# A change to a kernel

A Trainium2 kernel in raw Bass. Each change is traced through the code before it is run; then its result is given, and at the end why.

## The inputs

From the reference program:

~~~python
kernel_name = 'mk_prb_d1_jaxref_r8_8e6943'
~~~

The reference program's inputs, by name, type and shape:

~~~text
L0_attn_x: float32 [2, 1024, 128]
L0_attn_wq: float32 [1024, 128]
L0_attn_w_kv_down: float32 [64, 128]
L0_attn_w_k_up: float32 [1024, 64]
L0_attn_w_v_up: float32 [1024, 64]
L0_attn_wo: float32 [128, 1024]
L0_ffn_gate_weight: float32 [16, 128]
L0_ffn_expert_up: float32 [16, 128, 64]
L0_ffn_expert_down: float32 [16, 64, 128]
L0_ffn_shared_up: float32 [128, 256]
L0_ffn_shared_down: float32 [256, 128]
~~~

## The kernel

This version passes the check below. Parts that the changes do not touch are left out, as marked.

~~~python
from contextlib import ExitStack
import numpy as np
import concourse.bass as bass
from concourse import mybir
f32 = mybir.dt.float32
f32r = mybir.dt.float32r
bf16 = mybir.dt.bfloat16
ALU = mybir.AluOpType
ACT = mybir.ActivationFunctionType
AX = mybir.AxisListType
P = 128
B, S, D = 2, 1024, 128
HEADS, HD, LAT = 16, 64, 64
TILES = B * S // P
QB = S // P
QUADS = HEADS // 4
UNITS = B * QUADS
HALF = HD // 2
E, EI, SI = 16, 64, 256
CH = (E * EI + SI) // P
ECH = E * EI // P
GROUPS, TOPG, TOPK = 4, 2, 4
SCALING = 2.5
EPS = 1e-5
# ... lines 25 to 31 stand in the diff
def chunks_of(m):
    return 2 if step_of(m)[1] >= 4 else 1
CHUNKS = sum(chunks_of(m) for m in range(STEPS))
SECONDS = sum(chunks_of(m) - 1 for m in range(STEPS))
def chunks_before(m):
    return m // STEPS * CHUNKS + sum(chunks_of(n) for n in range(m % STEPS))
def seconds_before(m):
# ... lines 39 to 53 stand in the diff
    ctx = ExitStack()
    with ctx:
        def sb(name, shape, dt, into=ctx):
            return into.enter_context(nc.sbuf_tensor(name, shape, dt))
        def sem(name):
            return ctx.enter_context(nc.semaphore(name))
        acc = sb("acc", [P, TILES, P], f32)
        rope = sb("rope", [P, 2, S], f32)
        xT = sb("xT", [P, B * S], f32)
        lT = sb("lT", [P, B * S], f32r)
        wqT = sb("wqT", [P, 2 * QUADS, P], f32)
        wkT = sb("wkT", [P, 2 * QUADS, 2, P], f32r)
        wq_now = sb("wq_now", [P, 2, P], f32)
        wk_now = sb("wk_now", [P, 2, 2, P], f32r)
        lat = sb("lat", [P, TILES, LAT], f32)
        lat_now = [sb(f"lat_now{p}", [P, QB, LAT], f32) for p in range(2)]
        mix = sb("mix", [P, HEADS // 2, P], f32)
        ident = sb("ident", [P, P], f32)
# ... lines 72 to 79 stand in the diff
        early = ExitStack()
        with early:
            hid = sb("hid", [P, CH, TB], f32, early)
# ... lines 83 to 85 left out
            cT = sb("cT", [P, B * S], bf16, early)
# ... lines 87 to 89 left out
            wq_raw = sb("wq_raw", [P, 2 * QUADS, D], f32, early)
            wk_raw = sb("wk_raw", [P, 2 * QUADS, 2, LAT], f32, early)
# ... lines 92 to 102 left out
            stats = sb("stats", [P, TILES, 6], f32, early)
            mv = sb("mv", [P, TILES, 2], f32, early)
            std = sb("std", [P, 4, TILES], f32, early)
# ... lines 106 to 119 stand in the diff
            return weights.rearrange("p (g t) (h j) -> p t g h j", t=2, h=4)[:, t]
        in_ident, in_consts, in_small, in_wq, in_wk, in_wv, in_rope, in_exp = map(
            sem, "in_ident in_consts in_small in_wq in_wk in_wv in_rope in_exp".split())
        in_x = [sem("in_x0"), sem("in_x1")]
        zeroed, ln_var, ln_std, ln_done, dve_own = map(sem, "zeroed ln_var ln_std ln_done dve_own".split())
        consts_cast, first_pe, first_act, first_dve = map(sem, "consts_cast first_pe first_act first_dve".split())
        sig_exp, comb_done, combT_pe, combT_done = map(sem, "sig_exp comb_done combT_pe combT_done".split())
        up_pe, silu_act, gated, down_pe, down_added, hid_free = map(
            sem, "up_pe silu_act gated down_pe down_added hid_free".split())
        s_ready, max_ready, exp_done, rden_ready, p_ready = map(
            sem, "s_ready max_ready exp_done rden_ready p_ready".split())
        pt_ready, copied_act, copied_dve, pv_done, o_free = map(
            sem, "pt_ready copied_act copied_dve pv_done o_free".split())
        x_ready, x_free, prod_ready, turned_ready, hi_ready, lo_ready = map(
            sem, "x_ready x_free prod_ready turned_ready hi_ready lo_ready".split())
        in_stage, stored, divide_begun = sem("in_stage"), sem("stored"), sem("divide_begun")
        in_lat = [sem("in_lat0"), sem("in_lat1")]
        in_q = [sem("in_q0"), sem("in_q1")]
        in_k = [sem("in_k0"), sem("in_k1")]
        block = ctx.enter_context(nc.Block())
        @block.sync
        def _(sp):
            x_tiles = x.rearrange("b (i p) d -> p (b i) d", p=P)
            for half in range(2):
                tiles = slice(QB * half, QB * half + QB)
                sp.dma_start(acc[:, tiles, :], x_tiles[:, tiles, :]).then_inc(in_x[half], 16)
            for twice in range(2):
                sp.dma_start(wk_raw[:, :, twice, :], w_kup.rearrange("(c p) l -> p c l", p=P)).then_inc(in_wk, 16)
            sp.dma_start(lower[:], c_lower).then_inc(in_consts, 16)
            sp.dma_start(mask_raw[:], c_mask).then_inc(in_consts, 16)
            sp.dma_start(sel_raw[:], c_sel).then_inc(in_consts, 16)
            sp.dma_start(down[:, 0:ECH, :], e_down.rearrange("(c f) i h -> (f i) c h", f=2)).then_inc(in_exp, 16)
            sp.dma_start(down[:, ECH:, :], s_down.rearrange("(c p) h -> p c h", p=P)).then_inc(in_exp, 16)
            def stage_weights(n):
                g = n % QUADS
                sp.dma_start(wq_now[:], wqT[:, bass.ds(2 * g, 2), :]).then_inc(in_stage, 16)
                sp.dma_start(wk_now[:].bitcast(f32), wkT[:, bass.ds(2 * g, 2), :, :].bitcast(f32)).then_inc(in_stage, 16)
            def stage_latent(n, p):
                b = (n // QUADS) % B
                sp.dma_start(lat_now[p][:], lat[:, bass.ds(QB * b, QB), :]).then_inc(in_lat[p], 16)
            def stack_q(p):
                for a in range(2):
                    src = roped[HALF * (2 * p + a):HALF * (2 * p + a) + HALF, 0]
                    for h in range(2):
                        for t in range(2):
                            at = HD * h + HALF * t
                            sp.dma_start(qs[2 * p + a][at:at + HALF, :].bitcast(f32),
                                         src[:, h, t, :].bitcast(f32)).then_inc(in_q[p], 16)
            def stack_k(p):
                for a in range(2):
                    src = roped[HALF * (2 * p + a):HALF * (2 * p + a) + HALF, 1]
                    for h, dst in ((0, kh), (1, kl)):
                        for twice in range(2):
                            for t in range(2):
                                at = HD * twice + HALF * t
                                sp.dma_start(dst[2 * p + a][at:at + HALF, :].bitcast(f32),
                                             src[:, h, t, :].bitcast(f32)).then_inc(in_k[p], 16)
            sp.wait_ge(first_act, FIRST_ACT_LAT)
            sp.wait_ge(first_dve, FIRST_DVE_WK)
# ... lines 179 to 210 stand in the diff
        def _(pe):
            def done(ins):
                ins.then_inc(first_pe, 1)
            pe.wait_ge(in_ident, 16)
            pe.wait_ge(in_small, 16 * 3)
            nc.tensor.transpose(ps[:, 0, 0:P], wd_raw[:], ident[:])
            done(nc.tensor.transpose(ps[:, 0, P:P + E], gate_raw[:], ident[0:E, 0:E]))
            pe.wait_ge(in_wq, 16)
            for half in range(2):
                for c in range(4):
                    last = nc.tensor.transpose(ps[:, 1 + half, c * P:(c + 1) * P], wq_raw[:, 4 * half + c, :], ident[:])
                done(last)
            pe.wait_ge(in_wk, 16 * 2)
            for half in range(2):
                for c in range(4):
                    last = nc.tensor.transpose(ps[:, 3 + half, c * P:(c + 1) * P],
# ... lines 227 to 229 left out
            for half in range(2):
                for c in range(4):
                    last = nc.tensor.transpose(ps[:, 5 + half, c * P:(c + 1) * P], wo_raw[:, 4 * half + c, :], ident[:])
                done(last)
            for b, bank in enumerate((7, 0, 1, 2)):
# ... lines 235 to 242 left out
            for i in range(TILES):
                last = nc.tensor.matmul(ps[:, 3, i * E:(i + 1) * E], xT[:, i * P:(i + 1) * P], gateT[:],
# ... lines 245 to 247 left out
            for c in range(4):
                done(nc.tensor.matmul(ps[:, 4 + c, :], wdT[:], xT[:, c * TB:(c + 1) * TB], start=True, stop=True))
            for half in range(2):
                for i in range(QB):
                    last = nc.tensor.matmul(ps[:, half, i * LAT:(i + 1) * LAT],
                                            xT[:, (QB * half + i) * P:(QB * half + i + 1) * P], wdT[:, 0:LAT],
                                            start=True, stop=True)
                done(last)
            for half in range(2):
                if half:
                    pe.wait_ge(first_act, 12)
                for c in range(4):
                    for a in range(2):
                        rows = slice(HD * a, HD * a + HD)
                        last = nc.tensor.matmul(ps[rows, 2 + half, c * P:(c + 1) * P], wv_raw[rows, 4 * half + c, :],
                                                woT[rows, 4 * half + c, :], start=True, stop=True)
# ... lines 264 to 274 stand in the diff
            pe.wait_ge(consts_cast, 3)
            pe.wait_ge(in_exp, 64)
            pe.wait_ge(in_stage, 32)
            pe.wait_ge(comb_done, 1)
            for i in range(TILES):
                bank = ps[:, 2 + i // 8, :].bitcast(bf16)
                last = nc.tensor.transpose(bank[:, i % 8 * P:(i % 8 + 1) * P], comb3[:, i, :], identb[:])
            last.then_inc(combT_pe, 1)
            pe.wait_ge(combT_done, 1)
            with pe.Fori(0, PASSES) as w:
                for k in range(PASS_CH + DOWN_LAG):
                    if k < PASS_CH:
                        c = k % CH
                        cols = bass.ds(w * (2 * TB) + k // CH * TB, TB)
# ... lines 289 to 293 left out
                        last = nc.tensor.matmul(ps[:, k % 2, :], up[:, c * P:(c + 1) * P], xT[:, cols],
                                                start=True, stop=True)
                        if c < ECH:
# ... lines 297 to 307 stand in the diff
                        if c < ECH:
                            pe.wait_ge(gated, w * (2 * ECH) + gated_upto(d))
                        else:
                            pe.wait_ge(silu_act, w * PASS_CH + d + 1)
                        for i in range(TB // P):
                            last = nc.tensor.matmul(ps[:, 4 + d // CH, i * P:(i + 1) * P],
# ... lines 314 to 329 stand in the diff
                    if lo <= i * P < hi:
                        nc.tensor.matmul(out_ps[:, i * P:(i + 1) * P], identb[:], maskb[:], start=False, stop=False)
                    last = nc.tensor.matmul(out_ps[:, lo:hi], q, kl[n][:, lo:hi], start=False, stop=True)
                last.then_inc(s_ready, 1)
            def transposes(m, u, probs_count):
                _, i, _ = step_of(m)
                pe.wait_ge(p_ready, probs_count)
                for x_ in range(chunks_of(m)):
                    k = chunks_before(m) + x_ - 2
                    if k >= 0:
                        by, base, per = copier_of(k)
                        pe.wait_ge(copied_dve if by else copied_act, u * per + base)
                    for kb in range(4 * x_, min(4 * x_ + 4, i + 1)):
                        bank = PT0 + (chunks_before(m) + x_) % 2
                        last = nc.tensor.transpose(ps[:, bank, kb % 4 * P:(kb % 4 + 1) * P],
                                                   probs[:, m % 4, kb * P:(kb + 1) * P], ident[:])
                    last.then_inc(pt_ready, 1)
            def products(m, u):
                p, i, _ = step_of(m)
# ... lines 349 to 408 stand in the diff
                return nc.scalar.activation(dst, src, ACT.Copy, scale=scale)
            def copied(ins):
                ins.then_inc(first_act, 1)
            def bank4(bank):
                return ps[:, bank, :].rearrange("p (c n) -> p c n", c=4)
# ... lines 414 to 427 left out
            copy(wdT[:], ps[:, 0, 0:P])
            copied(copy(gateT[:], ps[:, 0, P:P + E]))
# ... lines 430 to 434 left out
            for half in range(2):
                act.wait_ge(first_pe, 4 + half)
                for t in range(2):
                    last = copy(quad_rows(wkT[:, 4 * half:4 * half + 4, 0, :], t), halves(3 + half, t))
                copied(last)
            for half in range(2):
                act.wait_ge(first_pe, 6 + half)
                copied(copy(woT[:, 4 * half:4 * half + 4, :], bank4(5 + half)))
            for b, bank in enumerate((7, 0, 1, 2)):
                act.wait_ge(first_pe, 8 + b)
                copied(copy(xT[:, b * TB:(b + 1) * TB], ps[:, bank, :]))
            act.wait_ge(first_pe, 12)
            copied(nc.scalar.activation(route[:, 0, :], ps[:, 3, 0:TILES * E], ACT.Exp, scale=-1.0))
            for c in range(4):
                act.wait_ge(first_pe, 13 + c)
                copied(copy(lT[:, c * TB:(c + 1) * TB], ps[:, 4 + c, :]))
            for half in range(2):
                act.wait_ge(first_pe, 17 + half)
                copied(copy(lat[:, QB * half:QB * half + QB, :],
                            ps[:, half, :].rearrange("p (i l) -> p i l", l=LAT)))
            for half in range(2):
                act.wait_ge(first_pe, 19 + half)
                copied(copy(mix[:, 4 * half:4 * half + 4, :], bank4(2 + half)))
            act.wait_ge(combT_pe, 1)
# ... lines 459 to 483 stand in the diff
                width = min(4, step_of(m)[1] + 1) * P
# ... lines 485 to 514 stand in the diff
            def then(ins):
                own[0] += 1
                ins.then_inc(dve_own, 1)
                dve.wait_ge(dve_own, own[0])
            for i in range(TILES):
                if i % QB == 0:
                    dve.wait_ge(in_x[i // QB], 16)
                last = nc.vector.bn_stats(stats[:, i, :], acc[:, i, :])
# ... lines 523 to 526 left out
            nc.vector.tensor_scalar(std[:, 0, :], mv[:, :, 1], EPS, None, ALU.add).then_inc(ln_var, 1)
            dve.wait_ge(ln_std, 1)
            then(nc.vector.reciprocal(std[:, 2, :], std[:, 1, :]))
            then(nc.vector.tensor_tensor(std[:, 3, :], std[:, 0, :], std[:, 2, :], ALU.mult))
            then(nc.vector.tensor_tensor(std[:, 2, :], std[:, 1, :], std[:, 3, :], ALU.add))
            then(nc.vector.tensor_scalar(std[:, 3, :], std[:, 2, :], 0.5, None, ALU.mult))
            then(nc.vector.reciprocal(std[:, 0, :], std[:, 3, :]))
            for i in range(TILES):
                nc.vector.tensor_scalar(xn[:, i, :], acc[:, i, :], mv[:, i, 0:1], std[:, 0, i:i + 1],
                                        ALU.subtract, ALU.mult).then_inc(ln_done, 1)
            for half in range(2):
                dve.wait_ge(first_act, 4 + half)
                for t in range(2):
                    hi = quad_rows(wkT[:, 4 * half:4 * half + 4, 0, :].bitcast(f32), t)
                    last = nc.vector.tensor_tensor(quad_rows(wkT[:, 4 * half:4 * half + 4, 1, :], t),
                                                   halves(3 + half, t), hi, ALU.subtract)
# ... lines 543 to 551 stand in the diff
                                               roped[:, tensor, 0, :, cols].bitcast(f32), ALU.subtract)
            dve.wait_ge(first_act, 12)
            G = TILES * GROUPS
            r_ = [route[:, n, :] for n in range(8)]
            then(nc.vector.tensor_scalar(r_[1], r_[0], 1.0, None, ALU.add))
# ... lines 557 to 569 left out
            then(nc.vector.tensor_tensor(gsum, first, second, ALU.add))
# ... lines 571 to 593 left out
            dve.wait_ge(zeroed, 1)
# ... lines 595 to 598 left out
            shift, at = 1, 0
            while shift < E:
                then(nc.vector.tensor_tensor(prefix[:, 1 - at, :, PAD:], prefix[:, at, :, PAD:],
                                             prefix[:, at, :, PAD - shift:PAD + E - shift], ALU.add))
                shift, at = 2 * shift, 1 - at
# ... lines 604 to 613 left out
            then(nc.vector.tensor_tensor(r_[7].rearrange("p (t e) -> p t e", e=E), chosen,
                                         r_[6][:, 0:TILES].unsqueeze(2).broadcast_to([P, TILES, E]), ALU.mult))
            then(nc.vector.tensor_scalar(r_[0], r_[7], SCALING, None, ALU.mult))
            rest = r_[0]
            for part in range(3):
# ... lines 619 to 622 left out
                else:
                    then(nc.vector.tensor_copy(to, left))
                    nxt = r_[1 + part]
                    then(nc.vector.tensor_tensor(nxt.rearrange("p (t e) -> p t e", e=E), left, to, ALU.subtract))
                    rest = nxt
            def add_down(w, block_):
                dve.wait_ge(down_pe, w * PASS_CH + (block_ + 1) * CH)
                rows = acc[:, bass.ds(w * (2 * TB // P) + block_ * (TB // P), TB // P), :]
                nc.vector.tensor_tensor(rows, rows, ps[:, 4 + block_, :].rearrange("p (c n) -> p c n", c=4),
                                        ALU.add).then_inc(down_added, 1)
            for c in range(4):
                dve.wait_ge(first_act, 13 + c)
                rows, cols = slice(LAT, 2 * LAT), slice(c * TB, (c + 1) * TB)
                nc.vector.tensor_tensor(lT[rows, cols], ps[rows, 4 + c, :], lT[rows, cols].bitcast(f32),
# ... lines 637 to 663 stand in the diff
                nc.vector.reciprocal(rden[:, m % 4:m % 4 + 1], den[:, m % 4:m % 4 + 1]).then_inc(rden_ready, 1)
            def copy_second(m, count):
                width = (step_of(m)[1] + 1 - 4) * P
                bank = PT0 + (chunks_before(m) + 1) % 2
# ... lines 668 to 712 stand in the diff
            nc.gpsimd.memset(prefix[:, :, :, 0:PAD], 0.0).then_inc(zeroed, 1)
            pool.wait_ge(in_ident, 16)
            nc.gpsimd.tensor_copy(identb[:], ident[:]).then_inc(consts_cast, 1)
# ... lines 716 to 733 stand in the diff
                pool.sem_inc(divide_begun)
# ... lines 735 to 754 stand in the diff
def copier_of(k):
    unit, k = k // CHUNKS, k % CHUNKS
    m = n = 0
    while n + chunks_of(m) <= k:
        n += chunks_of(m)
        m += 1
    if k - n:
        return 1, unit * SECONDS + seconds_before(m) + 1, SECONDS
    return 0, unit * STEPS + m + 1, STEPS
def kernel(L0_attn_x, L0_attn_wq, L0_attn_w_kv_down, L0_attn_w_k_up, L0_attn_w_v_up, L0_attn_wo,
           L0_ffn_gate_weight, L0_ffn_expert_up, L0_ffn_expert_down, L0_ffn_shared_up, L0_ffn_shared_down):
    import concourse.bacc as bacc
    from concourse.bass_utils import run_bass_kernel_spmd
    inv_freq = (np.float32(1.0) / np.float32(10000.0) ** (np.arange(0, HD, 2, dtype=np.float32) / np.float32(HD)))
    angle = (np.arange(S, dtype=np.float32)[None, :] * inv_freq[:, None]).astype(np.float32)
    rope = np.stack([np.cos(angle), np.sin(angle)], 1).astype(np.float32)
# ... lines 771 to 786 left out
    for name in list(arrays):
        a = np.ascontiguousarray(arrays[name])
        arrays[name] = a
        args.append(nc.dram_tensor(name, a.shape, mybir.dt.from_np(a.dtype), kind="ExternalInput").ap())
# ... lines 791 to 794 left out
~~~

## The check

Each version is built for the chip and then run in the instruction-level simulator with its race detector on. The run must end, and the outputs must be finite and agree with the reference within bounds. A version can fail by a data race, a semaphore race, a deadlock, NaN or inf, wrong values, a read of memory that it has not written, or a refusal by the build. The simulator fills memory that was never written with NaN and refuses most reads of bytes that still belong to an earlier tile.

## Change 1, to the kernel above

~~~diff
--- before.py
+++ after.py
@@ -25,7 +25,7 @@
 TB = 512
 LONG, SHORT = [7, 6, 5, 4], [0, 1, 2, 3]
 STEPS = 4 * QB
-S_AHEAD, T_AHEAD = 5, 2
+S_AHEAD, E_AHEAD, T_AHEAD = 5, 4, 2
 def step_of(m):
     m %= STEPS
     return m // (2 * QB), (SHORT if m % 2 else LONG)[m % (2 * QB) // 4], m % 4 // 2
@@ -39,15 +39,25 @@
     return m // STEPS * SECONDS + sum(chunks_of(n) - 1 for n in range(m % STEPS))
 def gated_upto(k):
     return k // CH * ECH + min(k % CH + 1, ECH)
-def half_of(s):
-    return slice(s % 2 * TB, s % 2 * TB + TB)
-BANK_USES = [(0, "R", 0), (1, "R", 1), (3, "R", 2), (4, "R", 3), (6, "R", 4), (7, "R", 5), (9, "R", 6), (10, "R", 7),
-             (12, "O", (1, 0)), (14, "O", (1, 1)), (18, "O", (0, 0)), (20, "O", (0, 1))]
+O_AFTER = 5
+R_AT = list(range(16))
+ADD_AT = [2 * z + 2 for z in range(8)]
+HI_AT = [2 * z + 3 for z in range(8)]
+LO_AT = [2 * z + 4 for z in range(8)]
+QW = S // 4
+PIECES, PROJECTIONS = 8, 8
+def quarter(z):
+    return slice(z % 4 * QW, z % 4 * QW + QW)
+BANK_USES = sorted([(at, "R", r) for r, at in enumerate(R_AT)] +
+                   [((4 * n + O_AFTER) % STEPS, "O", n) for n in range(PROJECTIONS)],
+                   key=lambda use: (use[0], use[1] == "R", use[2]))
 USES = len(BANK_USES)
-ADD_AT, HI_AT, LO_AT = [(2, 3), (5, 6), (8, 9), (11, 12)], [4, 7, 10, 13], [5, 8, 11, 14]
+LAST_R = max(n for n, use in enumerate(BANK_USES) if use[1] == "R")
+FIRST_USES = 2 * PIECES
 PAD = E // 2
 PASSES, PASS_CH, DOWN_LAG = B * S // (2 * TB), 2 * CH, 2
-EARLY_ROTARY = [(0, 0), (2, 1), (5, 4), (8, 5)]
+EARLY_PIECES = PIECES // PASSES
+EARLY_AT = [3 * n // 2 for n in range(2 * EARLY_PIECES)]
 Q_STACK_DMAS, K_STACK_DMAS = 2 * 4, 2 * 8
 def block_kernel(nc, x, wq, w_down, w_kup, w_vup, wo, gate, e_up, e_down, s_up, s_down,
                  c_rope, c_ident, c_mask, c_sel, c_lower, out):
@@ -72,8 +82,8 @@
         identb = sb("identb", [P, P], bf16)
         maskb = sb("maskb", [P, P], bf16)
         roped = sb("roped", [P, 2, 2, 2, S], f32r)
-        prod = sb("prod", [P, 2, 4, TB], f32)
-        turned = sb("turned", [P, 2, 2, TB], f32)
+        prod = sb("prod", [P, 2, 4, QW], f32)
+        turned = sb("turned", [P, 2, 2, QW], f32)
         negmax = sb("negmax", [P, 4], f32)
         den = sb("den", [P, 4], f32)
         rden = sb("rden", [P, 4], f32)
@@ -106,14 +116,20 @@
             route = sb("route", [P, 8, TILES * E], f32, early)
         probs = sb("probs", [P, 4, S], f32)
         probsT = sb("probsT", [P, 2, 2, S], f32)
-        oT = [sb("oT0", [P, S], f32), None]
+        oT = sb("oT", [P, 4, P], f32)
+        sb("spare", [P, S - 4 * P], f32)
         qs = [sb(f"qs{n}", [P, S], f32r) for n in range(4)]
         kh = [sb(f"kh{n}", [P, S], f32r) for n in range(4)]
         kl = [sb(f"kl{n}", [P, S], f32r) for n in range(4)]
-        oT[1] = sb("oT1", [P, S], f32)
         ps = ctx.enter_context(nc.psum_tensor("ps", [P, 8, TB], f32))
-        sco = [ps[:, 0:2, :].rearrange("p a n -> p (a n)"), ps[:, 2:4, :].rearrange("p a n -> p (a n)")]
-        PT0, OBANK, XBANK = 4, 6, 7
+        two = [ps[:, n:n + 2, :].rearrange("p a n -> p (a n)") for n in (0, 3)]
+        sco = [two[0], ps[:, 2, :], two[1], ps[:, 2, :]]
+        PT0, OBANK = 5, 7
+        xbank = ps[:, OBANK, 2 * P:4 * P]
+        def early_group(n):
+            return n // 4 * PIECES + n % 2
+        def early_cols(w, piece):
+            return bass.ds(w * (2 * QW) + piece % 2 * QW, QW)
         def halves(bank, t):
             return ps[:, bank, :].rearrange("p (g h t j) -> p t g h j", g=2, h=4, t=2)[:, t]
         def quad_rows(weights, t):
@@ -179,32 +195,32 @@
             stage_weights(0)
             for p in range(2):
                 stage_latent(0, p)
-            sp.wait_ge(x_ready, 8)
+            sp.wait_ge(x_ready, FIRST_USES)
             stage_weights(1)
             sp.wait_ge(combT_pe, 1)
             sp.wait_ge(consts_cast, 3)
             sp.wait_ge(first_pe, FIRST_JOBS)
-            sp.wait_ge(lo_ready, 4)
+            sp.wait_ge(lo_ready, PIECES)
             for p in range(2):
                 stack_q(p)
                 stack_k(p)
             with sp.Fori(0, UNITS) as u:
                 n = u + 1
-                sp.wait_ge(lo_ready, u * 4 + 6)
+                sp.wait_ge(lo_ready, u * PIECES + PIECES + 4)
                 sp.wait_ge(s_ready, u * STEPS + 16)
                 stack_q(0)
-                sp.wait_ge(x_ready, u * USES + 8 + 8)
+                sp.wait_ge(x_ready, u * USES + FIRST_USES + LAST_R + 1)
                 stage_weights(n + 1)
                 sp.wait_ge(pv_done, u * 16 + 8)
                 stage_latent(n, 0)
-                sp.wait_ge(lo_ready, u * 4 + 8)
+                sp.wait_ge(lo_ready, u * PIECES + 2 * PIECES)
                 stack_k(0)
                 sp.wait_ge(s_ready, u * STEPS + 32)
                 stack_q(1)
                 stack_k(1)
                 sp.wait_ge(pv_done, u * 16 + 16)
                 stage_latent(n, 1)
-            sp.wait_ge(x_free, UNITS * USES + 8 + 2)
+            sp.wait_ge(x_free, UNITS * USES + FIRST_USES + 1)
             sp.dma_start(out.rearrange("b (i p) d -> p (b i) d", p=P), acc[:]).then_inc(stored, 16)
             sp.wait_ge(stored, 16)
         @block.tensor
@@ -264,11 +280,11 @@
                 done(last)
             def rotary_product(r, cols):
                 t = r % 2
-                if r < 4:
-                    last = nc.tensor.matmul(ps[:, XBANK, :], wq_now[:, t, :], xT[:, cols], start=True, stop=True)
+                if r < 2 * PIECES // 2:
+                    last = nc.tensor.matmul(xbank, wq_now[:, t, :], xT[:, cols], start=True, stop=True)
                 else:
-                    nc.tensor.matmul(ps[:, XBANK, :], wk_now[:, t, 0, :], lT[:, cols], start=True, stop=False)
-                    last = nc.tensor.matmul(ps[:, XBANK, :], wk_now[:, t, 1, :], lT[:, cols], start=False, stop=True)
+                    nc.tensor.matmul(xbank, wk_now[:, t, 0, :], lT[:, cols], start=True, stop=False)
+                    last = nc.tensor.matmul(xbank, wk_now[:, t, 1, :], lT[:, cols], start=False, stop=True)
                 last.then_inc(x_ready, 1)
             pe.wait_ge(first_act, 20)
             pe.wait_ge(first_dve, 6)
@@ -297,11 +313,11 @@
                             last = nc.tensor.matmul(ps[:, 2 + k % 2, :], sel[:, c, :], cT[:, cols],
                                                     start=True, stop=True)
                         last.then_inc(up_pe, 1)
-                    for r_at, r in EARLY_ROTARY:
-                        if r_at == k:
-                            if r != EARLY_ROTARY[0][1]:
-                                pe.wait_ge(x_free, w * 4 + EARLY_ROTARY.index((r_at, r)))
-                            rotary_product(r, bass.ds(w * TB, TB))
+                    for n, at in enumerate(EARLY_AT):
+                        if at == k:
+                            if n:
+                                pe.wait_ge(x_free, w * len(EARLY_AT) + n)
+                            rotary_product(early_group(n), early_cols(w, n // 2))
                     d = k - DOWN_LAG
                     if d >= 0:
                         c = d % CH
@@ -314,16 +330,15 @@
                                                     hid[:, c, i * P:(i + 1) * P], down[:, c, :],
                                                     start=(c == 0 and i == 0), stop=(c == CH - 1 and i == TB // P - 1))
                         last.then_inc(down_pe, 1)
-                pe.wait_ge(x_free, w * 4 + 4)
+                pe.wait_ge(x_free, w * len(EARLY_AT) + len(EARLY_AT))
                 pe.wait_ge(down_added, w * 2 + 2)
             def scores(m, count):
                 p, i, a = step_of(m)
-                if m == 0 or m >= 2:
-                    if count is not None:
-                        pe.wait_ge(exp_done, count)
+                if count is not None:
+                    pe.wait_ge(exp_done, count)
                 n, width = 2 * p + a, (i + 1) * P
                 q = qs[n][:, i * P:(i + 1) * P]
-                out_ps = sco[m % 2]
+                out_ps = sco[m % 4]
                 for lo in range(0, width, TB):
                     hi = min(lo + TB, max(width, lo + 2 * P))
                     nc.tensor.matmul(out_ps[:, lo:hi], q, kh[n][:, lo:hi], start=True, stop=False)
@@ -349,60 +364,59 @@
                 k = m // 4 * 2 + m % 2
                 if k % 8 == 0:
                     pe.wait_ge(in_lat[p], u * 16 + 16)
-                pe.wait_ge(o_free, u * 16 + k + 1)
+                pe.wait_ge(o_free, u * 16 + max(k, 1))
                 pe.wait_ge(copied_act, u * STEPS + m + 1)
                 pe.wait_ge(copied_dve, u * SECONDS + seconds_before(m + 1))
                 for kb in range(i + 1):
                     for a in range(2):
-                        last = nc.tensor.matmul(ps[HD * a:HD * a + HD, OBANK, 0:P], lat_now[p][:, kb, :],
+                        last = nc.tensor.matmul(ps[HD * a:HD * a + HD, OBANK, k % 2 * P:k % 2 * P + P], lat_now[p][:, kb, :],
                                                 probsT[:, m % 2, a, kb * P:(kb + 1) * P],
                                                 start=(kb == 0), stop=(kb == i))
                 last.then_inc(pv_done, 1)
-            def project(p, half, m0, use):
+            def project(n, m0, use, outputs):
                 pe.wait_ge(x_free, use)
-                for c in range(4):
-                    i = 4 * half + c
-                    last = nc.tensor.matmul(ps[:, XBANK, c * P:(c + 1) * P], oT[p][:, i * P:(i + 1) * P],
+                pe.wait_ge(o_free, outputs)
+                for c in range(2):
+                    last = nc.tensor.matmul(xbank[:, c * P:(c + 1) * P], oT[:, (2 * n + 1 - c) % 4, :],
                                             mix[:, m0, :], start=True, stop=True)
                 last.then_inc(x_ready, 1)
-            for m in range(S_AHEAD):
-                if m == 0:
-                    pe.wait_ge(in_q[0], 16 * Q_STACK_DMAS)
-                    pe.wait_ge(in_k[0], 16 * K_STACK_DMAS)
-                scores(m, m - 1 if m >= 2 else None)
-                if m >= S_AHEAD - T_AHEAD:
-                    transposes(m - (S_AHEAD - T_AHEAD), 0, m - (S_AHEAD - T_AHEAD) + 1)
+            def bank_use(idx, u):
+                _, kind, arg = BANK_USES[idx]
+                use = u * USES + FIRST_USES + idx
+                if kind == "R":
+                    if arg == 0:
+                        pe.wait_ge(in_stage, u * 32 + 64)
+                    pe.wait_ge(x_free, use)
+                    rotary_product(arg, bass.ds((u + 1) // QUADS % B * S + arg // 2 % 4 * QW, QW))
+                elif 4 * arg + O_AFTER < STEPS:
+                    project(arg, u % QUADS * 2 + arg // 4, use, u * 16 + 2 * arg + 3)
+                else:
+                    project(arg, (u + QUADS - 1) % QUADS * 2 + arg // 4, use, u * 16 + 2 * arg + 3 - 16)
+            pe.wait_ge(in_q[0], 16 * Q_STACK_DMAS)
+            pe.wait_ge(in_k[0], 16 * K_STACK_DMAS)
+            for j in range(-S_AHEAD, 0):
+                m, t = j + S_AHEAD, j + T_AHEAD
+                if t >= 0:
+                    transposes(t, 0, t + 1)
+                scores(m, {3: 2, 4: 1}.get(m))
             with pe.Fori(0, UNITS) as u:
                 for j in range(STEPS):
-                    m = j + S_AHEAD
-                    if j % 4 >= 2:
-                        products(j, u)
+                    m, t = j + S_AHEAD, j + T_AHEAD
+                    uses = [idx for idx, use in enumerate(BANK_USES) if use[0] == j]
                     if m % 16 == 0:
                         p, later = step_of(m)[0], m // STEPS
                         pe.wait_ge(in_q[p], u * (16 * Q_STACK_DMAS) + 16 * Q_STACK_DMAS * (1 + later))
                         pe.wait_ge(in_k[p], u * (16 * K_STACK_DMAS) + 16 * K_STACK_DMAS * (1 + later))
-                    scores(m, u * STEPS + m - 1)
-                    transposes(j + T_AHEAD, u, u * STEPS + j + T_AHEAD + 1)
-                    if j == 0:
-                        pe.wait_ge(o_free, u * 16 + 1)
-                    for idx, (at, kind, arg) in enumerate(BANK_USES):
-                        if at != j:
-                            continue
-                        use = u * USES + 8 + idx
-                        if kind == "R":
-                            if arg == 0:
-                                pe.wait_ge(in_stage, u * 32 + 64)
-                            pe.wait_ge(x_free, use)
-                            rotary_product(arg, bass.ds((u + 1) // QUADS % B * S + arg % 4 // 2 * TB, TB))
-                        elif arg[0]:
-                            project(1, arg[1], (u + QUADS - 1) % QUADS * 2 + 1, use)
-                        else:
-                            if arg[1] == 0:
-                                pe.wait_ge(o_free, u * 16 + 9)
-                            project(0, arg[1], u % QUADS * 2, use)
-            pe.wait_ge(o_free, 16 * UNITS + 1)
-            for half in range(2):
-                project(1, half, 2 * QUADS - 1, UNITS * USES + 8 + half)
+                    if j % 2:
+                        scores(m, u * STEPS + m - 3)
+                        products(j + 1 if j % 4 == 1 else j, u)
+                        transposes(t, u, u * STEPS + t + 1)
+                    else:
+                        scores(m, u * STEPS + m - 1)
+                        transposes(t, u, u * STEPS + t + 1)
+                    for idx in uses:
+                        bank_use(idx, u)
+            project(PROJECTIONS - 1, 2 * QUADS - 1, UNITS * USES + FIRST_USES, 16 * UNITS + 1)
         @block.scalar
         def _(act):
             def copy(dst, src, scale=1.0):
@@ -459,25 +473,24 @@
             for half in range(2):
                 last = copy(cT[:, half * S:(half + 1) * S], ps[:, 2 + half, :].bitcast(bf16))
             last.then_inc(combT_done, 1)
-            def high(s, cols):
-                return copy(roped[:, s // 2, 0, :, cols], turned[:, s % 2, :, :])
-            def high_early(s, cols):
-                return copy(roped[:, s, 0, :, cols], turned[:, s, :, :])
+            def high(z, cols):
+                return copy(roped[:, z // 4, 0, :, cols], turned[:, z % 2, :, :])
             with act.Fori(0, PASSES) as w:
                 for k in range(PASS_CH):
                     act.wait_ge(up_pe, w * PASS_CH + k + 1)
                     if k >= CH:
                         act.wait_ge(down_pe, w * PASS_CH + k - CH + 1)
                     nc.scalar.activation(hid[:, k % CH, :], ps[:, k % 2, :], ACT.Silu).then_inc(silu_act, 1)
-                    for s in range(2):
-                        if k == EARLY_ROTARY[2 * s + 1][0] + 3:
-                            act.wait_ge(turned_ready, w * 2 + s + 1)
-                            high_early(s, bass.ds(w * TB, TB)).then_inc(hi_ready, 1)
+                    for n in range(EARLY_PIECES):
+                        if k == EARLY_AT[2 * n + 1] + 2:
+                            act.wait_ge(turned_ready, w * EARLY_PIECES + n + 1)
+                            nc.scalar.activation(roped[:, n // 2, 0, :, early_cols(w, n)], turned[:, n % 2, :, :],
+                                                 ACT.Copy).then_inc(hi_ready, 1)
                 act.wait_ge(down_pe, w * PASS_CH + PASS_CH)
             def softmax_exp(m, count):
                 width = (step_of(m)[1] + 1) * P
                 act.wait_ge(max_ready, count)
-                nc.scalar.activation(probs[:, m % 4, 0:width], sco[m % 2][:, 0:width], ACT.Exp,
+                nc.scalar.activation(probs[:, m % 4, 0:width], sco[m % 4][:, 0:width], ACT.Exp,
                                      bias=negmax[:, m % 4:m % 4 + 1],
                                      accum_out=den[:, m % 4:m % 4 + 1]).then_inc(exp_done, 1)
             def copy_first(m, count):
@@ -485,30 +498,25 @@
                 act.wait_ge(pt_ready, count)
                 bank = PT0 + chunks_before(m) % 2
                 copy(probsT[:, m % 2, m % 4 // 2, 0:width], ps[:, bank, 0:width]).then_inc(copied_act, 1)
-            act.sem_inc(o_free)
-            for m in range(S_AHEAD):
-                softmax_exp(m, m + 1)
-                if m >= S_AHEAD - T_AHEAD:
-                    t = m - (S_AHEAD - T_AHEAD)
-                    copy_first(t, chunks_before(t) + 1)
+            for j in range(-E_AHEAD, 0):
+                softmax_exp(j + E_AHEAD, j + E_AHEAD + 1)
+                if j + T_AHEAD >= 0:
+                    copy_first(j + T_AHEAD, chunks_before(j + T_AHEAD) + 1)
             with act.Fori(0, UNITS) as u:
                 for j in range(STEPS):
-                    if j % 4 >= 2:
-                        p, i, _ = step_of(j)
-                        act.wait_ge(pv_done, u * 16 + j // 4 * 2 + j % 2 + 1)
-                        copy(oT[p][:, i * P:(i + 1) * P], ps[:, OBANK, 0:P]).then_inc(o_free, 1)
-                    if j % 2 == 0:
-                        softmax_exp(j + S_AHEAD, u * STEPS + j + S_AHEAD + 1)
+                    softmax_exp(j + E_AHEAD, u * STEPS + j + E_AHEAD + 1)
+                    if j % 2:
+                        k = j // 2
+                        act.wait_ge(pv_done, u * 16 + k + 1)
+                        copy(oT[:, k % 4, :], ps[:, OBANK, k % 2 * P:k % 2 * P + P]).then_inc(o_free, 1)
                     copy_first(j + T_AHEAD, u * CHUNKS + chunks_before(j + T_AHEAD) + 1)
-                    if j % 2:
-                        softmax_exp(j + S_AHEAD, u * STEPS + j + S_AHEAD + 1)
-                    for s in range(4):
-                        if HI_AT[s] == j:
-                            act.wait_ge(turned_ready, u * 4 + 4 + s + 1)
-                            if s == 0:
+                    for z in range(PIECES):
+                        if HI_AT[z] == j:
+                            act.wait_ge(turned_ready, u * PIECES + PIECES + z + 1)
+                            if z == 0:
                                 act.wait_ge(in_q[1], u * (16 * Q_STACK_DMAS) + 16 * Q_STACK_DMAS)
                                 act.wait_ge(in_k[1], u * (16 * K_STACK_DMAS) + 16 * K_STACK_DMAS)
-                            high(s, half_of(s)).then_inc(hi_ready, 1)
+                            high(z, quarter(z)).then_inc(hi_ready, 1)
         @block.vector
         def _(dve):
             own = [0]
@@ -543,9 +551,8 @@
                 last.then_inc(first_dve, 1)
             cos, sin = rope[:, 0, :], rope[:, 1, :]
             def turn(slot, t, cols):
-                src = ps[:, XBANK, :]
-                nc.vector.tensor_tensor(prod[:, slot, 2 * t + 0, :], src, (sin if t else cos)[:, cols], ALU.mult)
-                return nc.vector.tensor_tensor(prod[:, slot, 2 * t + 1, :], src, (cos if t else sin)[:, cols],
+                nc.vector.tensor_tensor(prod[:, slot, 2 * t + 0, :], xbank, (sin if t else cos)[:, cols], ALU.mult)
+                return nc.vector.tensor_tensor(prod[:, slot, 2 * t + 1, :], xbank, (cos if t else sin)[:, cols],
                                                ALU.mult)
             def low(tensor, slot, cols):
                 return nc.vector.tensor_tensor(roped[:, tensor, 1, :, cols], turned[:, slot, :, :],
@@ -637,27 +644,28 @@
                                         ALU.subtract).then_inc(first_dve, 1)
             dve.wait_ge(in_rope, 16)
             with dve.Fori(0, PASSES) as w:
-                half = bass.ds(w * TB, TB)
                 for k in range(PASS_CH):
                     if k % CH < ECH:
                         dve.wait_ge(silu_act, w * PASS_CH + k + 1)
                         nc.vector.tensor_tensor(hid[:, k % CH, :], hid[:, k % CH, :], ps[:, 2 + k % 2, :],
                                                 ALU.mult).then_inc(gated, 1)
-                    for n, (r_at, r) in enumerate(EARLY_ROTARY):
-                        if r_at == k:
-                            dve.wait_ge(x_ready, w * 4 + n + 1)
-                            turn(n // 2, n % 2, half).then_inc(x_free, 1)
-                    for s in range(2):
-                        if k == EARLY_ROTARY[2 * s + 1][0] + 4:
-                            dve.wait_ge(hi_ready, w * 2 + s + 1)
-                            low(s, s, half).then_inc(lo_ready, 1)
+                    for n, at in enumerate(EARLY_AT):
+                        if at == k:
+                            dve.wait_ge(x_ready, w * len(EARLY_AT) + n + 1)
+                            if n % 2 == 0 and n >= 4:
+                                dve.wait_ge(turned_ready, w * EARLY_PIECES + n // 2 - 1)
+                            turn(n // 2 % 2, n % 2, early_cols(w, n // 2)).then_inc(x_free, 1)
+                    for n in range(EARLY_PIECES):
+                        if k == EARLY_AT[2 * n + 1] + 3:
+                            dve.wait_ge(hi_ready, w * EARLY_PIECES + n + 1)
+                            low(n // 2, n % 2, early_cols(w, n)).then_inc(lo_ready, 1)
                     if k == CH + DOWN_LAG:
                         add_down(w, 0)
                 add_down(w, 1)
             def row_max(m, count):
                 width = (step_of(m)[1] + 1) * P
                 dve.wait_ge(s_ready, count)
-                nc.vector.tensor_reduce(negmax[:, m % 4:m % 4 + 1], sco[m % 2][:, 0:width], AX.X, ALU.max,
+                nc.vector.tensor_reduce(negmax[:, m % 4:m % 4 + 1], sco[m % 4][:, 0:width], AX.X, ALU.max,
                                         negate=True).then_inc(max_ready, 1)
             def row_rden(m, count):
                 dve.wait_ge(exp_done, count)
@@ -668,45 +676,50 @@
                 dve.wait_ge(pt_ready, count)
                 nc.vector.tensor_copy(probsT[:, m % 2, m % 4 // 2, TB:TB + width],
                                       ps[:, bank, 0:width]).then_inc(copied_dve, 1)
-            def add_projected(use, tile0):
+            def add_projected(use, n, batch):
+                lower_i, gap = SHORT[n % 4], LONG[n % 4] - SHORT[n % 4]
                 dve.wait_ge(x_ready, use)
-                rows = acc[:, bass.ds(tile0, 4), :]
-                nc.vector.tensor_tensor(rows, rows, ps[:, XBANK, :].rearrange("p (c n) -> p c n", c=4),
+                rows = acc[:, bass.ds(batch * QB + lower_i, 2, step=gap), :]
+                nc.vector.tensor_tensor(rows, rows, xbank.rearrange("p (c n) -> p c n", c=2),
                                         ALU.add).then_inc(x_free, 1)
-            for m in range(S_AHEAD):
+            def bank_use(idx, u):
+                _, kind, arg = BANK_USES[idx]
+                use = u * USES + FIRST_USES + idx + 1
+                if kind == "R":
+                    z, t = arg // 2, arg % 2
+                    if t == 0:
+                        dve.wait_ge(turned_ready, u * PIECES + PIECES + z - 1)
+                    dve.wait_ge(x_ready, use)
+                    turn(z % 2, t, quarter(z)).then_inc(x_free, 1)
+                elif 4 * arg + O_AFTER < STEPS:
+                    add_projected(use, arg, u // QUADS)
+                else:
+                    add_projected(use, arg, u // (QUADS + 1))
+            for j in range(-S_AHEAD, 0):
+                m, e, t = j + S_AHEAD, j + E_AHEAD, j + T_AHEAD
+                if t >= 0 and chunks_of(t) == 2:
+                    copy_second(t, chunks_before(t) + 2)
+                if e >= 0:
+                    row_rden(e, e + 1)
                 row_max(m, m + 1)
-                if m >= 1:
-                    row_rden(m - 1, m)
-                if m >= S_AHEAD - T_AHEAD:
-                    t = m - (S_AHEAD - T_AHEAD)
-                    if chunks_of(t) == 2:
-                        copy_second(t, chunks_before(t) + 2)
             with dve.Fori(0, UNITS) as u:
                 for j in range(STEPS):
+                    m, e, t = j + S_AHEAD, j + E_AHEAD, j + T_AHEAD
                     if j % 2:
-                        row_rden(j + S_AHEAD - 1, u * STEPS + j + S_AHEAD)
-                    row_max(j + S_AHEAD, u * STEPS + j + S_AHEAD + 1)
-                    if j % 2 == 0:
-                        row_rden(j + S_AHEAD - 1, u * STEPS + j + S_AHEAD)
-                    if chunks_of(j + T_AHEAD) == 2:
-                        copy_second(j + T_AHEAD, u * CHUNKS + chunks_before(j + T_AHEAD) + 2)
-                    for idx, (at, kind, arg) in enumerate(BANK_USES):
-                        if at != j:
-                            continue
-                        use = u * USES + 8 + idx + 1
-                        if kind == "R":
-                            dve.wait_ge(x_ready, use)
-                            turn(arg // 2 % 2, arg % 2, half_of(arg // 2)).then_inc(x_free, 1)
-                        elif arg[0]:
-                            add_projected(use, u // (QUADS + 1) * QB + 4 * arg[1])
-                        else:
-                            add_projected(use, u // QUADS * QB + 4 * arg[1])
-                    for s in range(4):
-                        if LO_AT[s] == j:
-                            dve.wait_ge(hi_ready, u * 4 + 4 + s + 1)
-                            low(s // 2, s % 2, half_of(s)).then_inc(lo_ready, 1)
-            for half in range(2):
-                add_projected(UNITS * USES + 8 + half + 1, (B - 1) * QB + 4 * half)
+                        row_rden(e, u * STEPS + e + 1)
+                        row_max(m, u * STEPS + m + 1)
+                    else:
+                        row_max(m, u * STEPS + m + 1)
+                        row_rden(e, u * STEPS + e + 1)
+                        copy_second(t, u * CHUNKS + chunks_before(t) + 2)
+                    for idx, use in enumerate(BANK_USES):
+                        if use[0] == j:
+                            bank_use(idx, u)
+                    for z in range(PIECES):
+                        if LO_AT[z] == j:
+                            dve.wait_ge(hi_ready, u * PIECES + PIECES + z + 1)
+                            low(z // 4, z % 2, quarter(z)).then_inc(lo_ready, 1)
+            add_projected(UNITS * USES + FIRST_USES + 1, PROJECTIONS - 1, B - 1)
         @block.gpsimd
         def _(pool):
             nc.gpsimd.memset(comb3[:], 0.0)
@@ -716,18 +729,17 @@
             pool.wait_ge(in_consts, 16 * 3)
             nc.gpsimd.tensor_copy(maskb[:], mask_raw[:]).then_inc(consts_cast, 1)
             nc.gpsimd.tensor_copy(sel[:].rearrange("p c n -> p (c n)"), sel_raw[:]).then_inc(consts_cast, 1)
-            def rotate_a(s):
-                return nc.gpsimd.tensor_tensor(turned[:, s % 2, 0, :], prod[:, s % 2, 0, :], prod[:, s % 2, 2, :],
-                                               ALU.subtract)
-            def rotate_b(s):
-                return nc.gpsimd.tensor_tensor(turned[:, s % 2, 1, :], prod[:, s % 2, 3, :], prod[:, s % 2, 1, :],
-                                               ALU.add)
+            def rotate(slot):
+                nc.gpsimd.tensor_tensor(turned[:, slot, 0, :], prod[:, slot, 0, :], prod[:, slot, 2, :], ALU.subtract)
+                nc.gpsimd.tensor_tensor(turned[:, slot, 1, :], prod[:, slot, 3, :], prod[:, slot, 1, :],
+                                        ALU.add).then_inc(turned_ready, 1)
             with pool.Fori(0, PASSES) as w:
-                for s in range(2):
-                    pool.wait_ge(x_free, w * 4 + 2 * s + 2)
-                    rotate_a(s)
-                    rotate_b(s).then_inc(turned_ready, 1)
-                pool.wait_ge(lo_ready, w * 2 + 2)
+                for n in range(EARLY_PIECES):
+                    pool.wait_ge(x_free, w * len(EARLY_AT) + 2 * n + 2)
+                    if n >= 2:
+                        pool.wait_ge(lo_ready, w * EARLY_PIECES + n - 1)
+                    rotate(n % 2)
+                pool.wait_ge(lo_ready, w * EARLY_PIECES + EARLY_PIECES)
             def divide(m, count):
                 width = (step_of(m)[1] + 1) * P
                 pool.wait_ge(rden_ready, count)
@@ -735,20 +747,19 @@
                 row = probs[:, m % 4, 0:width]
                 nc.gpsimd.tensor_scalar(row, row, rden[:, m % 4:m % 4 + 1], 1.0, ALU.mult, ALU.mult)\
                     .then_inc(p_ready, 1)
-            pool.wait_ge(combT_pe, 1)
-            nc.gpsimd.memset(oT[1][:], 0.0).then_inc(zeroed, 1)
-            for m in range(S_AHEAD - 1):
+            pool.wait_ge(down_added, B * S // TB)
+            nc.gpsimd.memset(oT[:], 0.0).then_inc(o_free, 1)
+            for m in range(E_AHEAD):
                 divide(m, m + 1)
             with pool.Fori(0, UNITS) as u:
                 for j in range(STEPS):
-                    divide(j + S_AHEAD - 1, u * STEPS + j + S_AHEAD)
-                    for s in range(4):
-                        if ADD_AT[s][0] == j:
-                            upto = [i for i, (_, kind, arg) in enumerate(BANK_USES) if kind == "R" and arg == 2 * s + 1]
-                            pool.wait_ge(x_free, u * USES + 8 + upto[0] + 1)
-                            rotate_a(s)
-                        if ADD_AT[s][1] == j:
-                            rotate_b(s).then_inc(turned_ready, 1)
+                    divide(j + E_AHEAD, u * STEPS + j + E_AHEAD + 1)
+                    for z in range(PIECES):
+                        if ADD_AT[z] == j:
+                            upto = BANK_USES.index((R_AT[2 * z + 1], "R", 2 * z + 1))
+                            pool.wait_ge(x_free, u * USES + FIRST_USES + upto + 1)
+                            pool.wait_ge(lo_ready, u * PIECES + PIECES + z - 1)
+                            rotate(z % 2)
 FIRST_JOBS = 20
 FIRST_ACT_LAT = 18
 FIRST_DVE_WK = 2
~~~

### Trace

1. Hunks in order.
- Constants: `E_AHEAD`=4; 16 R uses at j=0..15; 8 O uses at j=5,9,...,29, and n=7 at j=1; `USES`=24, `FIRST_USES`=16, `EARLY_AT`=[0,1,3,4,6,7,9,10].
- `prod`, `turned` narrow to 256 columns.
- `oT` becomes a 4-slot ring plus `spare`; `sco` = banks 0-1, 2, 3-4, 2; `PT0`=5 (banks 5, 6); `OBANK`=7; `xbank` = bank 7, columns 256..511.
- SP: new counts on `x_ready`, `lo_ready`, `x_free`.
- PE: rotary and projection write `xbank`; `products` writes bank 7, columns 0..255; the wait becomes `max(k, 1)`; the loop is reordered.
- ACT: exp runs `E_AHEAD` ahead; the `oT` copy moves to odd j; `act.sem_inc(o_free)` is removed.
- DVE: `turn` and `add_projected` read `xbank`.
- Pool: `rotate`; the `oT` memset increments `o_free` after `down_added`.

2. Bank 7 now has four users on all 128 partitions: PE writes columns 0..255 (`products`), PE writes 256..511 (rotary, project), ACT reads 0..255 (the `oT` copy), DVE reads 256..511. Before the change these sat in banks 6 and 7, each with one writer and one reader. The Trainium skill's page "PSUM — Partial Sum Buffer" states that two different engines on the same bank and quadrant at once collide even at disjoint columns, reads against reads included. The question is whether semaphores order every cross-engine pair in bank 7.

3. Early passes. Bank 7 carries only rotary writes and `turn` reads. PE waits `x_free >= w*8+n` before use n, and the loop tail waits `w*8+8`. DVE waits `x_ready >= w*8+n+1`. The alternation is strict.
- `prod` slot reuse: at n=4 DVE waits `turned_ready >= w*4+1`, which means piece 0 is rotated.
- `turned` slot reuse: Pool at piece 2 waits `lo_ready >= w*4+1`.
- Progress: high of piece 0 comes at k=3, low at k=4, and DVE's n=4 at k=6. No cycle appears.
- Group index: `early_group(4)`=8 selects the K branch, since `r < 8` is false.

4. Prologue on PE. For j=-5..-1, m=0..4 and t=-3..1.
- m=3 uses bank 2 and waits `exp_done >= 2` (exp 1 read bank 2).
- m=4 uses banks 0-1 and waits `exp_done >= 1`.
- Odd m are SHORT with i≤3, so the width is at most 512, which fits one bank.
- `transposes(0)` precedes `scores(3)` and needs `p_ready` 1, from divide 0, rden 0 and exp 0. DVE issues `row_max(0)`, then `row_rden(0)`, `row_max(1)`. ACT issues exps 0, 1, 2, then `copy_first(0)`. Exp 2 needs scores 2, already issued. The prologue advances.

5. Unit 0, j=0.
- PE: `scores(5)` waits `exp_done >= 4`; then `transposes(2)`; then R0 waits `x_free >= 16` and writes `xbank`, making `x_ready` 17.
- DVE: `row_max(5)`, `row_rden(4)`, `copy_second(2)`, then waits `turned_ready >= 7` and `x_ready >= 17`, and `turn` issues two `tensor_tensor` reads of bank 7. `x_free` becomes 17 when they finish.

6. Unit 0, j=1 on PE. `scores(6)` waits `exp_done >= 3`. Then `products(2, 0)` runs with k = 2//4*2 + 0 = 0.
- Its waits are `in_lat`, `o_free >= 1`, `copied_act >= 3` and `copied_dve >= seconds_before(3)` = 2.
- `copied_dve` 2 comes from `copy_second(2)`, which DVE issues before the turn of R0.
- `copied_act` 3 comes from `copy_first(2)`, at ACT's j=0, after exp 4. Exp 4 needs `row_max(4)` from the prologue. Nothing in that chain passes through DVE's turn.
- `o_free` 1 is the Pool memset, done long before.
- The `x_free >= 17` wait comes only later, in `bank_use` for O7, after `products` and `transposes`. The two lines of `products` between `step_of(m)` and `k` are adjacent printed lines, so no wait is hidden there.

So the matmuls into `ps[.., OBANK, 0:128]` (8 key blocks × 2 halves, all four quadrants) become ready as soon as `copy_second(2)` completes. That is when DVE begins reading `ps[:, 7, 256:512]`, one instruction later. A PE write and a DVE read of bank 7 have no order between them, and they are likely to overlap in time.

7. The ACT side of the same bank. At j=1 ACT waits `pv_done >= 1` and copies columns 0..127 to `oT[:,0]`. PE meanwhile runs `transposes(3)` and then O7, which waits `x_free >= 17` and `o_free >= 2*7+3-16` = 1. The count 1 is the memset, not this copy (which makes 2). O7's matmuls into bank 7 are therefore unordered against ACT's read. DVE's `add_projected` and the following R1 `turn` are likewise unordered against that ACT read. With `max(k, 1)`, product k at u=0 waits only for copy k-2: k=2 waits for 2, which is the memset plus copy 0. This is right by address for two alternating slots, but product k writes bank 7 while copy k-1 may still be reading it. The pattern recurs in every unit.

8. Accumulation bits in bank 7. PE issues each group contiguously: the `products` halves lie in different quadrant pairs, and each starts with `start=True`. The K rotary pair is adjacent, and the projections are single matmuls. No `start` lands inside another open group, so the written-bits give correct sums.

9. `oT` ring. Project n reads slots (2n+1)%4 and 2n%4 and waits `o_free >= u*16+2n+3`, which covers copies up to k=2n+1.
- Product order at j=1 is m=2 (LONG) and at j=3 is m=3 (SHORT). So c=0 reads the SHORT output, matching `lower_i` first with step `gap`.
- For n=0, tiles 0 and 7; for n=7, tiles 3 and 4.
- Overwrite of slot 0 by copy k=4 at j=9 follows `pv_done` 5, which PE issues after project 0 at j=5.
- At u=0, O7 reads zeroed slots 3 and 2, written by the memset and ordered by `o_free` 1. It adds zeros.
- The memset over aliased early memory waits `down_added >= 4`. Which early tensor it aliases depends on lines left out.

10. Remaining counts.
- The final `x_free` is 8·24+16+1 = 209, as SP waits.
- `LAST_R`: uses up to j=15 are 16 R plus O at 1, 5, 9, 13, giving 20 uses, so the index is 19 and SP waits `u*24+36`. This matches.
- The `lo_ready` waits are u*8+12 (Q quarters) and u*8+16 (K quarters).
- Batch for O7, `u // 5`: u=4 gives 0 (unit 3) and u=5 gives 1 (unit 4). Both are correct.
- `scores` at odd j has m even and waits for exp m-4, the last reader of the same banks. At even j it waits for exp m-2.
- The removed `zeroed` increment leaves the `prefix` memset as the single producer for `wait_ge(zeroed, 1)`.
- SBUF shrinks by 12 KiB (`prod`, `turned`) plus 4 KiB (`oT`).

11. Weighing. Counts, indices and accumulation groups close, and no deadlock shows in the prologue or the first steps. The fault met first is the sharing of bank 7: at u=0, j=1, `products(2)` on PE is unordered against DVE's R0 `turn`, and O7 against ACT's `oT` copy. The missing order holds on every schedule. The columns are disjoint, and the Trainium skill does not say whether the simulator's detector works by bank or by byte, so a pass remains possible. The forecast is a PSUM bank conflict reported as a data race.

Verdict before the run: it fails with a data race (chance of passing: 15 in 100).

### Result

The version failed with a data race.

~~~text
PsumBankConflict: PSUM bank conflict (core 0): PE WRITE(ps) and the earlier DVE READ(ps) both use PSUM bank 7, partitions 0-31, and nothing orders them: the earlier instruction is DVE instruction #208 and engine PE is only synchronized with DVE instructions through #206.
Prior Instruction I-2638 : DVE TensorTensor out=[dt.float32@prod_set+256:[[2048, 128], [1, 256]]] in=[dt.float32@ps_set+3840:[[4096, 128], [1, 256]], dt.float32@rope_set+1024:[[2048, 128], [1, 256]]] op=AluOpType.mult  update:S[x_free]++1
Current Instruction I-768 :  PE Matmult wait:S[copied_dve]>=R[PE_tmp_765] out=[dt.float32@ps_set+3584:[[4096, 64], [1, 128]]] in=[dt.float32@probsT_set:[[4096, 128], [1, 128]], dt.float32@lat_now0_set:[[512, 128], [1, 64]]] start_tensor_calc=True stop_tensor_calc=False tile_size=(128, 64) tile_position=(0, 0) 
~~~

## Trying a fix

Steps 6 and 7 found it. DVE #208, one past #206, reads `ps_set+3840` as a `turn`; PE's Matmult writes `+3584` from `products`. Both bank-7 writers need every earlier `x_free` and `o_free`, including `max(k, 1)`, which lets copy k-1 overlap product k.

~~~diff
--- before.py
+++ after.py
@@ -365,5 +365,6 @@
                 if k % 8 == 0:
                     pe.wait_ge(in_lat[p], u * 16 + 16)
-                pe.wait_ge(o_free, u * 16 + max(k, 1))
+                pe.wait_ge(o_free, u * 16 + k + 1)
+                pe.wait_ge(x_free, u * USES + FIRST_USES + sum(use[0] < 2 * k + 1 for use in BANK_USES))
                 pe.wait_ge(copied_act, u * STEPS + m + 1)
                 pe.wait_ge(copied_dve, u * SECONDS + seconds_before(m + 1))
@@ -382,6 +383,7 @@
                 last.then_inc(x_ready, 1)
             def bank_use(idx, u):
-                _, kind, arg = BANK_USES[idx]
+                at, kind, arg = BANK_USES[idx]
                 use = u * USES + FIRST_USES + idx
+                pe.wait_ge(o_free, u * 16 + (at + 1) // 2 + 1)
                 if kind == "R":
                     if arg == 0:
~~~

Product k runs at j=2k+1, so it now waits for all uses before that step and copy k-1. Each rotary or projection waits for all copies already due. Every bank-7 read therefore finishes before PE writes again, which also separates ACT from DVE. The new risk is deadlock: the awaited DVE turns need only scores and transposes from earlier PE steps, and copy k needs `row_max` of j+4, already fed. A second hidden race remains possible. Chance of passing: 85 in 100.

The patched version passed the check.

The pass bears out that ordering bank 7 removes the conflict; the patched version was not run on a chip. The patch cures it, giving up the overlap of `products` with pending `turn` reads. Three slips in the try: "one past #206" should be two; `max(k, 1)` let nothing overlap, since `copied_act >= m + 1` already follows copy k-1; and the awaited turns need more than scores and transposes. They also need their rotary products and, through `row_rden`, which waits for an exp that ACT queues after copy k-1, the earlier `products`. All of these come from earlier PE steps, so the conclusion about deadlock stands. Changing `max(k, 1)` was unneeded, and no run tested either hunk alone.

## Why change 1 failed

The rule comes from the Trainium skill's page "PSUM — Partial Sum Buffer", and the message agrees: two engines may not use one bank and quadrant at once, whatever the columns. The passing kernel had `PT0, OBANK, XBANK = 4, 6, 7`, so `o_free` and `x_free` each guarded a bank of its own.

On a chip an overlap raises `PSUM_COLLISION` and corrupts DVE's reads (not run).

The trace in hindsight. The forecast was right. Step 6 decided it: `products(2, 0)` waits on DVE only through `copied_dve` 2, which precedes `turn`.

Step 7 is false in "product k writes bank 7 while copy k-1 may still be reading it". Product k also waits `copied_act >= m + 1` (plus 32 per unit). For k=1 that is 4, `copy_first(3)`, which ACT queues right after copy 0; k=2 needs 7 and k=3 needs 8, each queued behind copy k-1. Its other pairs, O7, its `add_projected` and R1's `turn` against copy 0, are unordered as stated (not run alone). In the patched version the `o_free` wait in `bank_use` orders them.

The message settles step 11's doubt: for two engines in one PSUM bank and quadrant the detector does not go by byte, since it names a bank and partitions for disjoint columns. Step 9's aliasing of the `oT` memset rested on left-out lines.

To carry over. When a change packs two results into disjoint columns of one PSUM bank, list every engine that touches the bank and find a wait for each cross-engine pair that shares a quadrant of it. Waits that guard each column range separately do not order the bank.
